# A change to a kernel

A Trainium2 kernel in raw Bass. Each change is traced through the code before it is run; then its result is given, and at the end why.

## The inputs

From the reference program:

~~~python
kernel_name = 'mk_conv_seq_d2_conv_nchw96_r2_13c71b'
~~~

The reference program's inputs, by name, type and shape:

~~~text
x: float32 [16, 48, 32, 32]
L0_conv_fc1_w: float32 [48, 48]
L0_conv_fc1_b: float32 [48]
L0_conv_fc1_s: float32 [48]
L0_conv_fc1_t: float32 [48]
L0_conv_ew: float32 [96, 96]
L0_conv_eb: float32 [96]
L0_conv_es: float32 [96]
L0_conv_et: float32 [96]
L0_conv_fc2_w: float32 [48, 96]
L0_conv_fc2_b: float32 [48]
L0_conv_fc2_s: float32 [48]
L0_conv_fc2_t: float32 [48]
L1_conv_w_f: float32 [192, 96, 3, 3]
L1_conv_b_f: float32 [192]
L1_conv_w_b: float32 [192, 96, 3, 3]
L1_conv_b_b: float32 [192]
L1_conv_w_proj: float32 [48, 96]
L1_conv_gamma: float32 [48]
L1_conv_beta: float32 [48]
~~~

## The kernel

This version passes the check below. Parts that the changes do not touch are left out, as marked.

~~~python
from contextlib import ExitStack
import concourse.bass as bass
from concourse import mybir
F32 = mybir.dt.float32
F32R = mybir.dt.float32r
U16 = mybir.dt.uint16
BF16 = mybir.dt.bfloat16
ALU = mybir.AluOpType
ACT = mybir.ActivationFunctionType
AX_X = mybir.AxisListType.X
P = 128
B, C, H, W = 16, 48, 32, 32
O = 2 * C
WS = 8
NODES = WS * WS
K = 9
KN = K - 1
PAIRS = B // 2
WROWS = H // WS
GROUPS = WROWS * PAIRS
WIN = 2 * (W // WS)
GN = WIN * NODES
HG = GN // 2
CHUNK = 512
CHUNKS = GROUPS * HG // CHUNK
HALF = 64
TOP = HALF + C
# ... lines 28 to 30 left out
SLOT = (W + 1) * B + 2
TAPS = 3
BX = B // 2
NX = BX * W
# ... lines 35 to 38 left out
def build(nc, xs, xrow, w1, ones_sel, col1, jcol, wedge, edge_scale, edge_shift, ident9, w2, col2,
          wl, wp, gb, comb, out):
    y_d = nc.dram_tensor("y_d", [2, 2, C, GROUPS * HG], F32, kind="Internal").ap()
    xn_d = nc.dram_tensor("xn_d", [2, C + 1, GROUPS * HG], F32, kind="Internal").ap()
    idx_d = nc.dram_tensor("idx_d", [GROUPS, WIN, NODES, KN], U16, kind="Internal").ap()
    x1_d = nc.dram_tensor("x1_d", [H, C, B, W], F32, kind="Internal").ap()
    hist_d = nc.dram_tensor("hist_d", [H, 2, C, B, W], F32, kind="Internal").ap()
    with ExitStack() as ctx:
        def sem(name):
            return ctx.enter_context(nc.semaphore(name))
        def sb_in(stack):
            return lambda name, shape, dt: stack.enter_context(nc.sbuf_tensor(name, shape, dt))
        sb = sb_in(ctx)
        with ExitStack() as sx:
            a = sb_in(sx)
# ... lines 54 to 66 stand in the diff
            t1 = a("t1", [P, 2], F32)
            t1_root = a("t1_root", [P, 1], F32)
            y_sq = a("y_sq", [P, 3, CHUNK], F32)
            nrm = a("nrm", [CHUNKS, CHUNK], F32)
            nmax = a("nmax", [CHUNKS, CHUNK], F32)
            nunit = a("nunit", [CHUNKS, CHUNK], F32)
            inv = a("inv", [CHUNKS, CHUNK], F32)
# ... lines 74 to 81 stand in the diff
            we_hi = a("we_hi", [P, 3, O], F32R)
            we_lo = a("we_lo", [P, 3, O], F32R)
            w2_sb = a("w2_sb", [O, C], F32)
            col2_sb = a("col2_sb", [P, 3], F32)
            t2 = a("t2", [P, 2], F32)
            with ExitStack() as s1:
                a = sb_in(s1)
                y_hl = a("y_hl", [P, 2, GN], F32R)
# ... lines 90 to 98 left out
                kl = a("kl", [P, 2, GN], F32)
# ... lines 100 to 109 left out
                minus = a("minus", [P, P], F32R)
                mask_l = a("mask_l", [NODES, 2, NODES], BF16)
                mask_r = a("mask_r", [NODES, Q, NODES], BF16)
        with ExitStack() as s2:
            a = sb_in(s2)
            wp_sb = a("wp_sb", [O, HALF], F32)
            gb_sb = a("gb_sb", [P, 2], F32)
            comb_sb = a("comb_sb", [P, 2, P], F32)
            bst = a("bst", [P, H // 2, 6], F32)
# ... lines 119 to 138 stand in the diff
        p_keys = ctx.enter_context(nc.psum_tensor("p_keys", [P, 512], F32))
        p_out = ctx.enter_context(nc.psum_tensor("p_out", [P, 512], F32))
        p_fc1 = (pz[:, 0], pz[:, 1], pz[:, 2])
        p_nrm = (p_keys, p_out)
        def p_inv(c):
            if c < CHUNKS // 2:
                return p_keys[:, :] if c % 2 else pz[:, 3]
            return pz[:, c % 4]
        p_y = (p_edge[:, 0], p_edge[:, 1])
# ... lines 148 to 160 stand in the diff
        def reg(v, lo, n):
            return slice(v + lo, v + lo + n) if isinstance(v, int) else bass.ds(v + lo, n)
        def later(v, n=1):
            return not isinstance(v, int) or v >= n
        def nth(j, b, k):
            return j * 2 + (b + k), (b + k) % 2, j + (b + k) // 2
        def exists(g):
            return not isinstance(g, int) or 0 <= g < GROUPS
        def turns(engine, turn):
            for b in range(2):
                turn(0, b)
            with engine.Fori(1, GROUPS // 2 - 3) as j:
                for b in range(2):
                    turn(j, b)
            for j in range(GROUPS // 2 - 3, GROUPS // 2):
                for b in range(2):
                    turn(j, b)
        def passed(engine, name):
# ... lines 179 to 194 stand in the diff
            sp.dma_start(col1_sb[:], col1).then_inc(S["consts0"], 16)
            sp.dma_start(sel_sb[:], ones_sel).then_inc(S["sel_here"], 16)
            for s in range(2):
                sp.dma_start(id_raw[HALF * s:HALF * s + HALF], ident9).then_inc(S["own_loaded"], 16)
            for dst, src in ((we_raw, wedge), (we_add, edge_shift)):
                sp.dma_start(dst[0:C], src[0:C]).then_inc(S["consts1"], 16)
                sp.dma_start(dst[C:O + 1], src[HALF:TOP + 1]).then_inc(S["consts1"], 16)
# ... lines 202 to 211 left out
            def store_unit(q):
                sp.wait_ge(S["unit_ready"], q + 1)
                for h in range(2):
                    dst = xn_d[h, C:C + 1].rearrange("o (q c n) -> (o q) c n", q=2, n=CHUNK)[q]
# ... lines 216 to 251 left out
            def store_x1(g, b, n):
                sp.wait_ge(S["x1_sum"], g + 1)
                wr = g // PAIRS
                p = g % PAIRS
                for h in range(2):
                    dst = x1_d[reg(wr * WS, 0, WS), :, reg(p, h * PAIRS, 1)]
# ... lines 258 to 285 left out
            sp.wait_ge(S["xn_stored1"], 32)
# ... lines 287 to 293 left out
            for b in range(4):
                sp.wait_ge(S[f"y_stored{b}"], 32 * (CHUNKS // 4))
# ... lines 296 to 298 left out
            sp.wait_ge(S["xn_stored2"], 32 * (CHUNKS // 2 - 2))
            load_keys(4, 0, 2)
            for c in range(10, CHUNKS):
                store_xn(c)
# ... lines 303 to 348 stand in the diff
                for q, row in ((0, s), (1, s * -1 + (H - 1))):
# ... lines 350 to 364 stand in the diff
                    step(j * 2 + (18 + b), b)
            sp.wait_ge(S["x1r_pads"], 1)
            with sp.Fori(0, 2) as j:
                for b in range(2):
                    i = j * 8 + 4 * b
                    sp.dma_start(x1r[0:C, reg(i, 0, 4)], x1_d[reg(i, H // 2, 4)].rearrange("r c b w -> c r (b w)")) \
# ... lines 371 to 386 left out
        def _(pe):
            pe.wait_ge(S["consts0"], 32)
            def norms(c):
                q, at = c // (CHUNKS // 2), c % (CHUNKS // 2)
# ... lines 391 to 400 left out
            def inverse(c):
                q, at = c // (CHUNKS // 2), c % (CHUNKS // 2)
# ... lines 403 to 413 left out
            def keys(g, b, n):
# ... lines 415 to 419 left out
                for w in range(WIN):
                    lo, at = NODES * w, NODES * (w // 2)
                    mm = pe.matmul(p_keys[HALF * (w % 2):HALF * (w % 2) + HALF, at:at + NODES],
# ... lines 423 to 425 left out
            def edges(g, b, n):
# ... lines 427 to 429 left out
                for t in range(Q):
# ... lines 431 to 434 left out
                    mm = pe.matmul(o, lhs, we_lo[0:O + 1, 0:2].rearrange("p a o -> p (a o)"), start=False, stop=True,
                                   skip_group_check=True)
                mm.then_inc(S["edge_mm"], 1)
            def edges_rest(g, b, n):
                pe.wait_ge(S["ab_high"], g + 1)
                for k in range(2):
                    mm = pe.matmul(p_edge[:, k, 0:4 * O], minus[:],
# ... lines 442 to 444 left out
            def own(g, b, n):
# ... lines 446 to 449 left out
                for h in range(2):
# ... lines 451 to 453 left out
                    mm = pe.matmul(o, we_lo[0:O + 1, 2], rhs, start=False, stop=True)
                mm.then_inc(S["self_mm"], 1)
            def gather(g, t, b):
# ... lines 457 to 461 left out
                for n, (part, which, moving) in enumerate(((ab_hi, 1, onehot[:, b, t]), (ab_lo, 1, onehot[:, b, t]),
                                                           (ab_hi, 0, ident[:]), (ab_lo, 0, ident[:]))):
                    for s in range(2):
                        rows = slice(HALF * s, HALF * s + HALF)
                        mm = pe.matmul(pz[0:O, 2 * (t % 2) + s, :], part[rows, b, t, which], moving[rows],
# ... lines 467 to 489 left out
            for c in range(1, CHUNKS):
                chunk(c)
                norms(c - 1)
                if c == 10:
                    pe.wait_ge(S["edge_w"], 2)
                    edges(0, 0, 0)
                if c == 12:
                    pe.wait_ge(S["masks_set"], 7)
# ... lines 498 to 504 left out
            pe.wait_ge(S["xn_done"], CHUNKS // 2)
# ... lines 506 to 510 left out
            for c in range(12, CHUNKS):
                inverse(c)
            own(0, 0, 0)
            keys(3, 1, 1)
# ... lines 515 to 543 stand in the diff
                if later(i, 2):
                    pe.wait_ge(S["y_kept"], i - 1)
                for q in range(2):
# ... lines 547 to 573 stand in the diff
            for q in range(2):
                mm = pe.matmul(p_comb[:, 4 * q:4 * q + 2], comb_sb[:, q], mv[:, :], start=True, stop=True)
            mm.then_inc(S["comb_mm"], 1)
        @block.scalar
        def _(act):
            parts = (0, 1, 2, 4, 8, 12, CHUNKS)
# ... lines 580 to 583 left out
            act.activation(t1_root[:], col1_sb[:, 1:2], ACT.Sqrt, scale=0.0).then_inc(S["table_here"], 1)
            def chunk(c):
# ... lines 586 to 588 left out
                act.activation(one_row(x_in, c), p_fc1[c % 3], ACT.Identity, bias=t1[:, 1:2],
                               scale=col1_sb[:, 1:2]).then_inc(S["y_ready"], 1)
                act.activation(y_sq[:, c % 3], p_fc1[c % 3], ACT.Square, bias=t1[:, 1:2],
                               scale=col1_sb[:, 1:2]).then_inc(S["y_sq_ready"], 1)
            def roots(q):
                act.wait_ge(S["nrm_done"], CHUNKS // 2 * (q + 1))
# ... lines 595 to 604 left out
            def ab_low(g, b, n):
                act.wait_ge(S["edge_rest"], g + 1)
                act.activation(ab_lo[:, b].rearrange("p (k q) a o -> p k (q a o)", k=2), p_edge[:, :, 0:4 * O],
                               ACT.Copy).then_inc(S["ab_low"], 1)
# ... lines 609 to 613 left out
            def gelu(g, t):
# ... lines 615 to 617 left out
                act.activation(gel[:, t % 2], pz[0:O, 2 * (t % 2):2 * (t % 2) + 2, :], ACT.Gelu) \
                    .then_inc(S["gelus"], 1)
            def fc2_out(g, b, n):
                act.wait_ge(S["fc2_done"], g + 1)
                if later(g):
                    act.wait_ge(S["x1_sum"], g)
                act.activation(side[HALF:TOP], p_out[HALF:TOP, :], ACT.Identity, bias=t2[HALF:TOP, 1:2],
# ... lines 625 to 631 stand in the diff
                        stage(*nth(j, b, k))
                g = nth(j, b, 0)[0]
                gelu(g, 0)
# ... lines 635 to 652 left out
            act.wait_ge(S["t2_ready"], 2)
            self_gelu(0, 0, 0)
            turns(act, turn)
# ... lines 656 to 707 stand in the diff
                    step(j * 2 + (1 + b), 1 - b)
            step(17, 1)
            step(18, 0)
            step(19, 1, projects=True)
            with act.Fori(1, H // 4 - 2) as j:
                for b in range(2):
                    step(j * 2 + (18 + b), b, projects=True)
# ... lines 715 to 721 left out
            with act.Fori(0, H // 2) as i:
                act.activation(one_row(y_sb, i), one_row(y_sb, i), ACT.Relu, bias=st[:, 7:8],
                               scale=st[:, 5:6]).then_inc(S["relus"], 1)
        @block.gpsimd
        def _(pool):
            pool.memset(y_hl[O:P].bitcast(F32), 1.0).then_inc(S["pads_set"], 1)
# ... lines 728 to 734 left out
            for s in range(2):
                rows = slice(32 * s, 32 * s + 32)
# ... lines 737 to 748 left out
            pool.tensor_tensor(we[0:O + 1, 2], we[0:O + 1, 2], we_add[0:O + 1, 0], ALU.add).then_inc(EP, 1)
            pool.wait_ge(EP, 6)
            pool.tensor_copy(we_hi[0:O + 1], we[0:O + 1]).then_inc(S["edge_w"], 1)
            pool.wait_ge(S["edge_w"], 1)
            pool.tensor_tensor(we_lo[0:O + 1], we[0:O + 1], we_hi[0:O + 1].bitcast(F32), ALU.subtract).then_inc(S["edge_w"], 1)
            pool.wait_ge(S["edge_w"], 2)
            for s in range(2):
                rows = slice(HALF * s, HALF * s + HALF)
                for q in range(2):
                    pool.tensor_scalar(minus[rows, NODES * q:NODES * q + NODES], own[rows, :, q],
                                       -1.0 if s == q else 0.0, 1.0, ALU.mult, ALU.mult).then_inc(S["masks_set"], 1)
                pool.wait_ge(S["masks_set"], 2 * s + 2)
            by_use = own[0:NODES].rearrange("p n k -> p k n")
            pool.tensor_scalar(mask_l[:], by_use[:, 0:2], LOWEST, 1.0, ALU.mult, ALU.mult).then_inc(S["masks_set"], 1)
            pool.tensor_copy(mask_r[:], by_use[:, 0:Q]).then_inc(S["masks_set"], 1)
            pool.wait_ge(S["masks_set"], 6)
            pool.tensor_copy(ident[:].rearrange("p (n k) -> p n k", k=KN), own[:, :, 0:KN]).then_inc(S["masks_set"], 1)
            pool.wait_ge(S["masks_set"], 7)
            def pads():
                pool.wait_ge(S["xn_stored0"], 64)
# ... lines 769 to 784 stand in the diff
                if later(n):
                    pool.wait_ge(S[f"x1_stored{b}"], n * 32)
                pool.tensor_tensor(kl[HALF:TOP, b], side[HALF:TOP], kr[HALF:TOP, b], ALU.add) \
# ... lines 788 to 794 stand in the diff
                    pool.wait_ge(S["topk_done"], nth(j, b, 4)[0])
# ... lines 796 to 808 stand in the diff
            dve.tensor_tensor(t1[:, 0:1], col1_sb[:, 0:1], col1_sb[:, 1:2], ALU.mult).then_inc(S["t1_ready"], 1)
            dve.wait_ge(S["t1_ready"], 1)
            dve.tensor_tensor(t1[:, 1:2], t1[:, 0:1], col1_sb[:, 2:3], ALU.add).then_inc(S["t1_ready"], 1)
# ... lines 812 to 819 left out
            def inverses(q):
                dve.wait_ge(S["nrm_ready"], q + 1)
                dve.tensor_scalar(nmax[:], nrm[:], 1e-12, None, ALU.max).then_inc(S["norm_parts"], 1)
                dve.tensor_scalar(nunit[:], nrm[:], 1e12, 1.0, ALU.mult, ALU.min).then_inc(S["norm_parts"], 1)
# ... lines 824 to 856 left out
            def one_hot(g, b, n, half):
# ... lines 858 to 861 left out
                dve.tensor_scalar(onehot[:, b, 2 * half:2 * half + 2], ib[:, b, 2 * half:2 * half + 2],
                                  jcol_sb[:, 0:1], None, ALU.is_equal).then_inc(S["onehots"], 1)
# ... lines 864 to 867 left out
            def maxima(g, b, n, t):
                dve.wait_ge(S["gelus"], g * 4 + (t + 1))
                if t == 0 and later(g, 2):
                    dve.wait_ge(S["fc2_done"], g - 1)
                dst = hmax[:, b, HG * (t // 2):HG * (t // 2) + HG] \
# ... lines 873 to 898 stand in the diff
                maxima(*now, 0)
                on(1, one_hot, 0)
                on(3, topk, 0)
                maxima(*now, 1)
                on(1, one_hot, 1)
                on(3, topk, 1)
# ... lines 905 to 913 stand in the diff
            dve.tensor_tensor(t2[HALF:TOP, 0:1], col2_sb[HALF:TOP, 0:1], col2_sb[HALF:TOP, 1:2], ALU.mult) \
                .then_inc(S["t2_ready"], 1)
            dve.wait_ge(S["t2_ready"], 1)
            dve.tensor_tensor(t2[HALF:TOP, 1:2], t2[HALF:TOP, 0:1], col2_sb[HALF:TOP, 2:3], ALU.add) \
# ... lines 918 to 932 left out
            dve.wait_ge(S["masks_set"], 7)
            for half in range(2):
                one_hot(0, 0, 0, half)
            for c in range(12, CHUNKS):
                normed(c)
# ... lines 938 to 980 stand in the diff
                for b in range(2):
                    step(j * 2 + (1 + b))
            dve.wait_ge(S["consts2"], 48)
            dve.tensor_scalar(wp_sb[:], wp_sb[:], 0.5, None, ALU.mult).then_inc(S["wp_ready"], 1)
            step(17)
            step(18)
# ... lines 987 to 994 left out
            dve.wait_ge(S["y_stats"], H // 2)
# ... lines 996 to 1013 left out
            with dve.Fori(0, H // 4) as j:
                dve.wait_ge(S["relus"], j * 2 + 2)
                for k in range(2):
                    row = one_row(y_sb, j * 2 + k)[0:TOP]
                    dve.tensor_tensor(row, row, one_row(x1r, j * 2 + k)[0:TOP], ALU.add).then_inc(S["summed"], 1)
def kernel(**inputs):
# ... lines 1020 to 1040 left out
    jcol = (np.arange(P, dtype=np.float32) % NODES).reshape(P, 1)
    ewt = f["L0_conv_ew"].T.reshape(2, C, O)
    wedge = z((P, 2, O), np.float32)
    wedge[0:C] = wedge[HALF:TOP] = ewt.transpose(1, 0, 2)
    wedge[TOP, 0] = f["L0_conv_eb"]
    edge_shift = z((P, 2, O), np.float32)
# ... lines 1047 to 1061 stand in the diff
    comb = z((P, 2, P), np.float32)
    for c in range(HALF):
        for q in range(2):
# ... lines 1065 to 1067 left out
    arrays = dict(xs=xs, xrow=xrow, w1=w1, ones_sel=ones_sel, col1=col1, jcol=jcol, wedge=wedge,
                  edge_scale=f["L0_conv_es"], edge_shift=edge_shift, ident9=ident9, w2=w2, col2=col2,
                  wl=wl, wp=wp, gb=gb, comb=comb)
    arrays = {k: np.ascontiguousarray(v) for k, v in arrays.items()}
    nc = bacc.Bacc("TRN2", target_bir_lowering=False, num_devices=1)
    aps = {k: nc.dram_tensor(k, v.shape, F32, kind="ExternalInput").ap()
# ... lines 1074 to 1079 left out
~~~

## The check

Each version is built for the chip and then run in the instruction-level simulator with its race detector on. The run must end, and the outputs must be finite and agree with the reference within bounds. A version can fail by a data race, a semaphore race, a deadlock, NaN or inf, wrong values, a read of memory that it has not written, or a refusal by the build. The simulator fills memory that was never written with NaN and refuses most reads of bytes that still belong to an earlier tile.

## Change 1, to the kernel above

~~~diff
--- before.py
+++ after.py
@@ -54,13 +54,9 @@
             a("before_stage_a", [P, H // 4, SLOT], F32)
             x_in = a("x_in", [P, CHUNKS, CHUNK], F32)
             y3 = a("y3", [P, 4, 2, CHUNK], F32R)
-        xh_hi = sb("xh_hi", [P, H, SLOT], F32R)
-        with ExitStack() as sx:
-            before_middle = sb_in(sx)("before_middle", [P, H // 4, SLOT], F32)
-            middle = sb_in(sx)("middle", [P, H // 2, SLOT], F32)
+        xh = sb("xh", [P, H, SLOT], F32R)
         with ExitStack() as sx:
             a = sb_in(sx)
-            a("before_norms", [P, H // 4, SLOT], F32)
             w1_sb = a("w1_sb", [P, P], F32)
             sel_sb = a("sel_sb", [P, CHUNKS, 2 * CHUNKS], F32)
             col1_sb = a("col1_sb", [P, 3], F32)
@@ -74,8 +70,17 @@
             unit = a("unit", [CHUNKS, 2, CHUNK], F32)
             inv_hl = a("inv_hl", [HALF, CHUNK], F32R)
             pick = a("pick", [HALF, CHUNKS, HALF], F32R)
-        x1r = middle[:, :, 0:B * W]
-        xh_lo = sb("xh_lo", [P, H, SLOT], F32R)
+        with ExitStack() as sx:
+            a = sb_in(sx)
+            wl_raw = a("wl_raw", [P, 3, 2, 2, TAPS, TOP], F32)
+            wl_head = a("wl_head", [P, 2, 2, TAPS, TOP], F32R)
+            wl_rest = a("wl_rest", [P, 2, 2, 2, TAPS, TOP], F32R)
+        x1r = sb("x1r", [P, H // 2, B * W], F32)
+        w_xh = sb("w_xh", [P, 2, 2, 2, TAPS, TOP], F32R)
+        w_e = sb("w_e", [P, 2, 2, TAPS, TOP], F32R)
+        ht = sb("ht", [P, 2, SLOT], F32R)
+        he = sb("he", [P, 2, SLOT], F32R)
+        c2 = sb("c2", [P, 2, B * W], F32)
         with ExitStack() as s01:
             a = sb_in(s01)
             jcol_sb = a("jcol_sb", [P, 1], F32)
@@ -119,20 +124,13 @@
             mv = a("mv", [P, 2], F32)
             st = a("st", [P, 8], F32)
             a("past_edge_weights", [P, 240], F32)
-            with ExitStack() as s2w:
-                wl_raw = sb_in(s2w)("wl_raw", [P, 2, 2, TAPS, TOP], F32)
+            tif = a("tif", [P, 2, B * W], F32)
+            tgo = a("tgo", [P, 2, B * W], F32)
+            cu = a("cu", [P, 2, B * W], F32)
+            cv = a("cv", [P, 2, B * W], F32)
+            tc = a("tc", [P, 2, B * W], F32)
+            h2 = a("h2", [P, 2, B * W], F32)
             hp = a("hp", [O, 2, 2, B * W], F32)
-            wl_hi = a("wl_hi", [P, 2, 2, TAPS, TOP], F32R)
-            wl_lo = a("wl_lo", [P, 2, 2, TAPS, TOP], F32R)
-            h2 = a("h2", [C, 2, 2, NX], F32)
-            ti = a("ti", [P, 2, NX], F32)
-            tf = a("tf", [P, 2, NX], F32)
-            tg = a("tg", [P, 2, NX], F32)
-            to = a("to", [P, 2, NX], F32)
-            cu = a("cu", [P, 2, NX], F32)
-            cv = a("cv", [P, 2, NX], F32)
-            c2 = a("c2", [P, 2, NX], F32)
-            tc = a("tc", [P, 2, NX], F32)
             y_sb = a("y_sb", [P, H // 2, B * W], F32)
         pz = ctx.enter_context(nc.psum_tensor("pz", [P, 4, 512], F32))
         p_edge = ctx.enter_context(nc.psum_tensor("p_edge", [P, 2, 512], F32))
@@ -148,13 +146,14 @@
         p_comb = p_keys
         names = """consts0 sel_here consts1 x_in0 x_in1 x_in2 x_in3 x_in4 x_in5 t1_ready table_here fc1_done y_ready y_sq_ready nrm_done
             y_hi_ready y_split y_stored0 y_stored1 y_stored2 y_stored3 nrm_ready norm_parts nrows_ready unit_ready pick_set t2_ready inv_mm xn_done
-            xn_stored0 xn_stored1 xn_stored2 xn_stored3 zeros_set rows_set pads_set own_loaded edge_parts edge_w masks_set
+            xn_stored0 xn_stored1 xn_stored2 xn_stored3 zeros_set pads_set own_loaded edge_parts edge_w masks_set
             y_loaded0 y_loaded1 x_loaded0 x_loaded1 xres_loaded0 xres_loaded1 keys_done
             topk_parts topk_done idx_stored0 idx_stored1 idx_here onehots edge_mm edge_rest ab_high ab_low
             self_mm self_gel z_done gelus maxed self_maxed fc2_done z2_ready x1_sum x1_hi x1_split
             x1_stored0 x1_stored1 sp_passed dve_passed
-            wl_loaded wl_scaled wl_split scan_init gates tanh_if tanh_go cells cell_parts tanh_c
-            h2_ready h_hi h_lo hist0 hist1 consts2 wp_ready hp_loaded0 hp_loaded1 y_mm y_kept y_stats
+            wl_loaded wl_scaled wl_split wl_moved scan_init gates tanh_if tanh_go cells cell_parts tanh_c
+            pool_passed x_twin00 x_twin01 x_twin10 x_twin11 x_third0 x_third1
+            h2_ready h_edge h_top h_lo hist0 hist1 consts2 wp_ready hp_loaded0 hp_loaded1 y_mm y_kept y_stats
             fold comb_mm stat x1r_pads x1r_loaded relus summed outs""".split()
         S = {n: sem(n) for n in names}
         block = ctx.enter_context(nc.Block())
@@ -179,16 +178,16 @@
             engine.sem_inc(S[name], 1)
         def one_row(t, i):
             return t[:, reg(i, 0, 1)].rearrange("p o n -> p (o n)")
-        def slots(t, g):
+        def slots(first, g):
             wr, p = g // PAIRS, g % PAIRS
-            return t[HALF:TOP, reg(wr * WS, 0, WS), 0:(W + 1) * B] \
+            return xh[first:first + C, reg(wr * WS, 0, WS), 0:(W + 1) * B] \
                 .rearrange("c r (h n) -> c h r n", h=2)[:, :, :, reg(p * (W + 1), 1, W)]
         def by_row(t):
             return t.rearrange("c (h r w) -> c h r w", h=2, w=W)
-        def h_rows(t, row, x):
-            at = (W + 1) * BX * x + 1
-            return t[0:C, reg(row, 0, 1), at:at + (W + 1) * BX] \
-                .rearrange("p o (b w) -> p (o b) w", w=W + 1)[:, :, 0:W]
+        def h_slots(t, first, d):
+            return t[first:first + C, d, 1:1 + (W + 1) * B].rearrange("p (b w) -> p b w", w=W + 1)[:, :, 0:W]
+        def row_of(s, d):
+            return s if d == 0 else s * -1 + (H - 1)
         @block.sync
         def _(sp):
             sp.dma_start(w1_sb[:], w1).then_inc(S["consts0"], 16)
@@ -303,46 +302,58 @@
             load_y(2, 0, 1)
             store_idx(2, 0, 1)
             spread_idx(2, 0, 1)
-            def fill_rows():
-                sp.wait_ge(S["xn_stored3"], 32 * (CHUNKS // 2 + 1))
-                sp.wait_ge(S["zeros_set"], 4)
-                ones = y_hl[O:O + 16].rearrange("p b n -> p (b n)")[:, 0:SLOT].rearrange("p (o n) -> p o n", o=1)
-                sp.dma_start(xh_hi[C:HALF].bitcast(F32), ones.bitcast(F32).to_broadcast([HALF - C, H, SLOT])) \
-                    .then_inc(S["rows_set"], 16)
-                zeros = minus[C:HALF, NODES:P].rearrange("p (o n) -> p o n", o=1).bitcast(F32)
-                sp.wait_ge(S["masks_set"], 7)
-                sp.dma_start(xh_lo[C:HALF].rearrange("p r n -> p (r n)").rearrange("p (o n) -> p o n", n=NODES)
-                             .bitcast(F32), zeros.to_broadcast([HALF - C, H * SLOT // NODES, NODES])) \
-                    .then_inc(S["rows_set"], 16)
             def load_scan_weights():
-                sp.wait_ge(S["self_mm"], GROUPS)
-                sp.wait_ge(S["onehots"], 2 * GROUPS)
                 sp.dma_start(wl_raw[:], wl).then_inc(S["wl_loaded"], 16)
+            def move_scan_weights():
+                sp.wait_ge(S["wl_split"], 4)
+                for k, first, n in ((0, C, HALF - C), (0, TOP, P - TOP), (1, C + 1, 1), (1, TOP, P - TOP)):
+                    sp.dma_start(w_xh[first:first + n, k].bitcast(F32), wl_rest[first:first + n, k].bitcast(F32)) \
+                        .then_inc(S["wl_moved"], 16)
+            def load_twins(s, d, b):
+                row = row_of(s, d)
+                for first, src in ((C, HALF), (TOP, HALF + 16)):
+                    sp.dma_start(xh[first:first + 16, reg(row, 0, 1), 0:SLOT - 1].bitcast(F32),
+                                 xh[src:src + 16, reg(row, 0, 1), 0:SLOT - 1].bitcast(F32)) \
+                        .then_inc(S[f"x_twin{d}{b}"], 16)
+            def load_third(s, d):
+                if later(s):
+                    sp.wait_ge(S["gates"], s * 4 + (2 * d - 2))
+                src = xh[HALF + 32:TOP, reg(row_of(s, d), 0, 1), 0:SLOT - 1].rearrange("p o n -> p (o n)")
+                sp.dma_start(ht[TOP:P, d, 0:SLOT - 1].bitcast(F32), src.bitcast(F32)) \
+                    .then_inc(S[f"x_third{d}"], 16)
             def turn(j, b):
-                if isinstance(j, int) and nth(j, b, 0)[0] == GROUPS - 1:
+                if isinstance(j, int) and nth(j, b, 0)[0] == GROUPS - 6:
                     load_scan_weights()
-                if isinstance(j, int) and nth(j, b, 0)[0] == 1:
-                    fill_rows()
+                if isinstance(j, int) and nth(j, b, 0)[0] == GROUPS - 2:
+                    for s in range(2):
+                        load_twins(s, 0, s)
+                    sp.wait_ge(S["pads_set"], 9)
+                    load_third(0, 0)
                 for k, stage in ((3, load_y), (0, load_xres), (3, store_idx), (-2, store_x1), (5, load_keys),
                                  (3, spread_idx)):
                     if exists(nth(j, b, k)[0]):
                         stage(*nth(j, b, k))
             turns(sp, turn)
             store_x1(GROUPS - 2, 0, GROUPS // 2 - 1)
+            move_scan_weights()
+            sp.wait_ge(S["x1_hi"], GROUPS)
+            for s in range(2):
+                load_twins(s, 1, s)
+            load_third(0, 1)
             store_x1(GROUPS - 1, 1, GROUPS // 2 - 1)
             for b in range(2):
                 sp.wait_ge(S[f"x1_stored{b}"], 32 * (GROUPS // 2))
+            sp.wait_ge(S["x1_split"], GROUPS)
             sp.dma_start(wp_sb[:], wp).then_inc(S["consts2"], 16)
             sp.dma_start(gb_sb[:], gb).then_inc(S["consts2"], 16)
             sp.dma_start(comb_sb[:], comb).then_inc(S["consts2"], 16)
-            def store_h(s, x):
-                sp.wait_ge(S["h2_ready"], s * 4 + (2 * x + 2))
-                for d, row in ((0, s), (1, s * -1 + (H - 1))):
-                    dst = hist_d[reg(row, 0, 1), d, :, BX * x:BX * x + BX].rearrange("o c b w -> (o c) (b w)")
-                    sp.dma_start(dst, h2[:, x, d]).then_inc(S[f"hist{x}"], 16)
+            def store_h(s, d):
+                sp.wait_ge(S["h2_ready"], s * 2 + (d + 1))
+                dst = hist_d[reg(row_of(s, d), 0, 1), d].rearrange("o c b w -> (o c) (b w)")
+                sp.dma_start(dst, h2[0:C, d]).then_inc(S[f"hist{d}"], 16)
             def load_h(s, b):
-                for x in range(2):
-                    sp.wait_ge(S[f"hist{x}"], s * 32 + 32)
+                for d in range(2):
+                    sp.wait_ge(S[f"hist{d}"], s * 16 + 16)
                     passed(sp, "sp_passed")
                 if later(s, H // 2 + 2):
                     sp.wait_ge(S["y_mm"], s - (H // 2 + 1))
@@ -350,15 +361,22 @@
                     sp.dma_start(hp[:, b, q], hist_d[reg(row, 0, 1)].rearrange("o d c b w -> (o d c) (b w)")) \
                         .then_inc(S[f"hp_loaded{b}"], 16)
             def step(s, b):
-                for x in range(2):
-                    store_h(s, x)
+                for d in range(2):
+                    if not isinstance(s, int) or s + 1 < H:
+                        load_third(s + 1, d)
+                    if not isinstance(s, int) or s + 2 < H:
+                        load_twins(s + 2, d, b)
+                    store_h(s, d)
                 if later(s, H // 2 + 1):
                     load_h(s - 1, 1 - b)
             step(0, 0)
             with sp.Fori(0, H // 4) as j:
                 for b in range(2):
-                    for x in range(2):
-                        store_h(j * 2 + (1 + b), x)
+                    s = j * 2 + (1 + b)
+                    for d in range(2):
+                        load_third(s + 1, d)
+                        load_twins(s + 2, d, 1 - b)
+                        store_h(s, d)
             step(17, 1)
             with sp.Fori(0, H // 4 - 4) as j:
                 for b in range(2):
@@ -515,29 +533,35 @@
             pe.wait_ge(S["xn_done"], CHUNKS)
             turns(pe, turn)
             fc2(GROUPS - 1, 1, GROUPS // 2 - 1)
-            pe.wait_ge(S["x1_split"], GROUPS)
-            pe.wait_ge(S["zeros_set"], 8)
-            pe.wait_ge(S["rows_set"], 32)
-            pe.wait_ge(S["wl_split"], 2)
-            def gates(s, x):
+            def x_part(s, d, b, n):
+                if later(s):
+                    pe.wait_ge(S["tanh_if"], s * 2 + (d - 1))
+                pe.wait_ge(S[f"x_twin{d}{b}"], n * 32 + 32)
                 for m in range(2):
-                    if later(s):
-                        pe.wait_ge(S["tanh_go" if m else "tanh_if"], s * 8 + (4 * x - 4))
-                    for d in range(2):
-                        if m == 0 and later(s):
-                            pe.wait_ge(S["h_hi"], s * 4 + (2 * x + d - 3))
-                        row = s if d == 0 else s * -1 + (H - 1)
-                        o = pz[0:TOP, 2 * x + m, NX * d:NX * d + NX]
-                        n = 0
-                        for src, wgt in ((xh_hi, wl_hi), (xh_hi, wl_lo), (xh_lo, wl_hi)):
-                            if n == 6 and m == 0 and later(s):
-                                pe.wait_ge(S["h_lo"], s * 4 + (2 * x + d - 3))
-                            for t in range(TAPS):
-                                at = (W + 1) * BX * x + t
-                                rhs = src[0:TOP, reg(row, 0, 1), at:at + (W + 1) * BX] \
-                                    .rearrange("p o (b w) -> p (o b) w", w=W + 1)[:, :, 0:W]
-                                mm = pe.matmul(o, wgt[0:TOP, d, m, t], rhs, start=(n == 0), stop=(n == 8))
-                                n += 1
+                    if m and later(s):
+                        pe.wait_ge(S["tanh_go"], s * 2 + (d - 1))
+                    for t in range(TAPS):
+                        rhs = xh[:, reg(row_of(s, d), 0, 1), t:t + (W + 1) * B] \
+                            .rearrange("p o (b w) -> p (o b) w", w=W + 1)[:, :, 0:W]
+                        pe.matmul(pz[0:TOP, 2 * d + m, :], w_xh[:, 0, d, m, t], rhs, start=(t == 0), stop=False)
+            def h_part(s, d):
+                if later(s):
+                    pe.wait_ge(S["h_top"], s * 2 + (d - 1))
+                    pe.wait_ge(S["h_edge"], s * 2 + (d - 1))
+                def moving(t, rows, k):
+                    return t[rows, d, k:k + (W + 1) * B].rearrange("p (b w) -> p b w", w=W + 1)[:, :, 0:W]
+                for t in range(TAPS):
+                    for m, src in ((0, ht), (1, he)):
+                        rows = slice(HALF * m, HALF * m + C)
+                        pe.matmul(pz[0:TOP, 2 * d + m, :], w_e[rows, d, m, t], moving(src, rows, t),
+                                  start=False, stop=False)
+                if later(s):
+                    pe.wait_ge(S["h_lo"], s * 2 + (d - 1))
+                pe.wait_ge(S[f"x_third{d}"], s * 16 + 16)
+                for m in range(2):
+                    for t in range(TAPS):
+                        mm = pe.matmul(pz[0:TOP, 2 * d + m, :], w_xh[:, 1, d, m, t], moving(ht, slice(0, P), t),
+                                       start=False, stop=(t == TAPS - 1))
                     mm.then_inc(S["gates"], 1)
             def project(i, b, n):
                 pe.wait_ge(S[f"hp_loaded{b}"], n * 32 + 32)
@@ -547,27 +571,45 @@
                     mm = pe.matmul(p_y[b][HALF * q:HALF * q + HALF, :], wp_sb[:, :], hp[:, b, q],
                                    start=True, stop=True)
                 mm.then_inc(S["y_mm"], 1)
-            def step(s, b):
-                for x in range(2):
-                    gates(s, x)
+            def step(s, b, n):
+                h_part(s, 0)
+                x_part(s, 1, b, n)
+                h_part(s, 1)
+                if not isinstance(s, int) or s + 1 < H:
+                    x_part(s + 1, 0, 1 - b, n + b)
                 if later(s, H // 2 + 2):
                     project(s - (H // 2 + 2), b, (s - (H // 2 + 2)) // 2)
-            step(0, 0)
+            pe.wait_ge(S["gelus"], 4 * GROUPS)
+            pe.wait_ge(S["wl_split"], 4)
+            pe.wait_ge(S["wl_moved"], 64)
+            pe.wait_ge(S["zeros_set"], 2)
+            x_part(0, 0, 0, 0)
+            h_part(0, 0)
+            pe.wait_ge(S["x1_split"], GROUPS)
+            x_part(0, 1, 0, 0)
+            h_part(0, 1)
+            x_part(1, 0, 1, 0)
             with pe.Fori(0, H // 4) as j:
                 for b in range(2):
-                    for x in range(2):
-                        gates(j * 2 + (1 + b), x)
-            step(17, 1)
+                    s = j * 2 + (1 + b)
+                    h_part(s, 0)
+                    x_part(s, 1, 1 - b, j + b)
+                    h_part(s, 1)
+                    x_part(s + 1, 0, b, j + 1)
+            step(17, 1, 8)
             pe.wait_ge(S["wp_ready"], 1)
-            step(18, 0)
-            step(19, 1)
+            step(18, 0, 9)
+            step(19, 1, 9)
             with pe.Fori(1, H // 4 - 2) as j:
                 for b in range(2):
-                    for x in range(2):
-                        gates(j * 2 + (18 + b), x)
+                    s = j * 2 + (18 + b)
+                    h_part(s, 0)
+                    x_part(s, 1, b, j + 9)
+                    h_part(s, 1)
+                    x_part(s + 1, 0, 1 - b, j + (9 + b))
                     project(j * 2 + b, b, j)
-            step(30, 0)
-            step(31, 1)
+            step(30, 0, 15)
+            step(31, 1, 15)
             project(14, 0, 7)
             project(15, 1, 7)
             pe.wait_ge(S["fold"], 1)
@@ -625,7 +667,7 @@
                                scale=col2_sb[HALF:TOP, 1:2]).then_inc(S["z2_ready"], 1)
             def x1_high(g, b, n):
                 act.wait_ge(S["x1_sum"], g + 1)
-                act.activation(slots(xh_hi, g), by_row(kl[HALF:TOP, b]), ACT.Copy).then_inc(S["x1_hi"], 1)
+                act.activation(slots(HALF, g), by_row(kl[HALF:TOP, b]), ACT.Copy).then_inc(S["x1_hi"], 1)
             def turn(j, b):
                 def on(k, stage):
                     if exists(nth(j, b, k)[0]):
@@ -656,52 +698,41 @@
             x1_high(GROUPS - 2, 0, GROUPS // 2 - 1)
             fc2_out(GROUPS - 1, 1, GROUPS // 2 - 1)
             x1_high(GROUPS - 1, 1, GROUPS // 2 - 1)
-            act.wait_ge(S["scan_init"], 4)
-            def tanh_gate(s, x, m, d, dst, at):
-                act.activation(dst[HALF * d:HALF * d + C, x],
-                               pz[at:at + C, 2 * x + m, NX * d:NX * d + NX], ACT.Tanh) \
-                    .then_inc(S["tanh_go" if m else "tanh_if"], 1)
-            def gate_i(s, x):
-                act.wait_ge(S["gates"], s * 4 + (2 * x + 1))
+            def tanh_i_f(s, d):
+                act.wait_ge(S["gates"], s * 4 + (2 * d + 1))
                 if later(s):
-                    act.wait_ge(S["cell_parts"], s * 2 + (x - 1))
-                for d in range(2):
-                    tanh_gate(s, x, 0, d, ti, 0)
-            def gate_f(s, x):
-                for d in range(2):
-                    tanh_gate(s, x, 0, d, tf, HALF)
-            def gates_g_o(s, x):
-                act.wait_ge(S["gates"], s * 4 + (2 * x + 2))
+                    act.wait_ge(S["cell_parts"], s * 2 + (d - 1))
+                act.activation(tif[0:TOP, d], pz[0:TOP, 2 * d, :], ACT.Tanh).then_inc(S["tanh_if"], 1)
+            def tanh_g_o(s, d):
+                act.wait_ge(S["gates"], s * 4 + (2 * d + 2))
                 if later(s):
-                    act.wait_ge(S["h2_ready"], s * 4 + (2 * x - 2))
-                for d in range(2):
-                    tanh_gate(s, x, 1, d, tg, 0)
-                for d in range(2):
-                    tanh_gate(s, x, 1, d, to, HALF)
+                    act.wait_ge(S["h2_ready"], s * 2 + (d - 1))
+                act.activation(tgo[0:TOP, d], pz[0:TOP, 2 * d + 1, :], ACT.Tanh).then_inc(S["tanh_go"], 1)
+            def tanh_cell(s, d):
+                act.wait_ge(S["cells"], s * 2 + (d + 1))
+                act.activation(tc[HALF:TOP, d], c2[HALF:TOP, d], ACT.Tanh, scale=0.5).then_inc(S["tanh_c"], 1)
+            def h_edge(s, d):
+                act.wait_ge(S["h2_ready"], s * 2 + (d + 1))
+                act.activation(h_slots(he, HALF, d), h2[0:C, d].rearrange("p (b w) -> p b w", w=W), ACT.Copy) \
+                    .then_inc(S["h_edge"], 1)
             def keep(i, b):
                 act.wait_ge(S["y_mm"], i + 1)
                 act.activation(one_row(y_sb, i), p_y[b], ACT.Copy).then_inc(S["y_kept"], 1)
             def step(s, b, projects=False):
-                for x in range(2):
-                    gates_g_o(s, x)
-                    act.wait_ge(S["cells"], s * 2 + (x + 1))
-                    act.activation(tc[0:TOP, x], c2[0:TOP, x], ACT.Tanh, scale=0.5).then_inc(S["tanh_c"], 1)
-                    more = x == 0 or not (isinstance(s, int) and s == H - 1)
-                    following = (s, 1) if x == 0 else (s + 1, 0)
-                    if more:
-                        gate_i(*following)
-                    for d, row in ((0, s + 1), (1, s * -1 + (H - 2))):
-                        if isinstance(s, int) and s == H - 1:
-                            break
-                        act.wait_ge(S["h2_ready"], s * 4 + (2 * x + d + 1))
-                        act.activation(h_rows(xh_hi, row, x), h2[:, x, d].rearrange("p (b w) -> p b w", w=W),
-                                       ACT.Copy).then_inc(S["h_hi"], 1)
-                    if more:
-                        gate_f(*following)
-                    if x == 0 and projects:
+                for d in range(2):
+                    tanh_g_o(s, d)
+                    if d == 0 and later(s):
+                        h_edge(s - 1, 1)
+                    if d == 1 and (not isinstance(s, int) or s + 1 < H):
+                        h_edge(s, 0)
+                    tanh_cell(s, d)
+                    if d == 0:
+                        tanh_i_f(s, 1)
+                    elif not isinstance(s, int) or s + 1 < H:
+                        tanh_i_f(s + 1, 0)
+                    if d == 0 and projects:
                         keep(s - (H // 2 + 3), 1 - b)
-            gate_i(0, 0)
-            gate_f(0, 0)
+            tanh_i_f(0, 0)
             step(0, 0)
             with act.Fori(0, H // 4) as j:
                 for b in range(2):
@@ -769,16 +800,42 @@
                 pool.wait_ge(S["xn_stored1"], 32)
                 pool.wait_ge(S["xn_stored2"], 32 * (CHUNKS // 2 - 2))
                 pool.wait_ge(S["xn_stored3"], 32 * (CHUNKS // 2 + 1))
-                n = 0
-                for part in (slice(0, HALF), slice(HALF, P)):
-                    for t in (xh_hi, xh_lo):
-                        pool.memset(t[part, :, 0:(W + 1) * B + 1:W + 1].bitcast(F32), 0.0).then_inc(S["zeros_set"], 1)
-                        n += 1
-                    pool.wait_ge(S["zeros_set"], n)
-                for t in (xh_hi, xh_lo):
-                    for row in (0, H - 1):
-                        pool.memset(t[0:C, row].bitcast(F32), 0.0).then_inc(S["zeros_set"], 1)
-                pool.wait_ge(S["zeros_set"], 8)
+                for n, part in enumerate((slice(0, HALF), slice(HALF, P))):
+                    pool.memset(xh[part, :, 0:(W + 1) * B + 1:W + 1].bitcast(F32), 0.0).then_inc(S["zeros_set"], 1)
+                    pool.wait_ge(S["zeros_set"], n + 1)
+            def scan_state():
+                for k, (t, rows, v) in enumerate(((ht, slice(32, HALF), 1.0), (ht, slice(0, C), 0.0),
+                                                  (ht, slice(HALF, TOP), 0.0), (he, slice(HALF, TOP), 0.0))):
+                    pool.memset(t[rows].bitcast(F32), v).then_inc(S["pads_set"], 1)
+                    pool.wait_ge(S["pads_set"], 5 + k)
+                pool.memset(c2[HALF:P], 0.0).then_inc(S["pads_set"], 1)
+                pool.wait_ge(S["pads_set"], 9)
+            def scan_weights(part):
+                def scaled(ap, n):
+                    pool.tensor_scalar(ap, ap, 0.5, 1.0, ALU.mult, ALU.mult).then_inc(S["wl_scaled"], 1)
+                    pool.wait_ge(S["wl_scaled"], n)
+                pool.wait_ge(S["x1_sum"], GROUPS - 5 + part)
+                if part == 0:
+                    pool.wait_ge(S["wl_loaded"], 16)
+                    for k in range(3):
+                        scaled(wl_raw[:, k, :, 0], 2 * k + 1)
+                        scaled(wl_raw[:, k, :, 1, :, HALF:TOP], 2 * k + 2)
+                elif part == 1:
+                    scaled(wl_raw[0:C, 1], 7)
+                    scaled(wl_raw[HALF:TOP, 1], 8)
+                    scaled(wl_raw[:, 2], 9)
+                elif part == 2:
+                    pool.tensor_copy(wl_head[:], wl_raw[:, 2]).then_inc(S["wl_split"], 1)
+                    pool.tensor_copy(w_xh[:], wl_raw[:, 0:2]).then_inc(S["wl_split"], 1)
+                    pool.wait_ge(S["wl_split"], 2)
+                elif part == 3:
+                    pool.tensor_tensor(w_e[:], wl_raw[:, 2], wl_head[:].bitcast(F32), ALU.subtract) \
+                        .then_inc(S["wl_split"], 1)
+                    pool.wait_ge(S["wl_split"], 3)
+                else:
+                    pool.tensor_tensor(wl_rest[:], wl_raw[:, 0:2], w_xh[:].bitcast(F32), ALU.subtract) \
+                        .then_inc(S["wl_split"], 1)
+                    pool.wait_ge(S["wl_split"], 4)
             def residual(g, b, n):
                 pool.wait_ge(S["z2_ready"], g + 1)
                 pool.wait_ge(S[f"xres_loaded{b}"], n * 16 + 16)
@@ -788,7 +845,7 @@
                     .then_inc(S["x1_sum"], 1)
             def x1_low(g, b, n):
                 pool.wait_ge(S["x1_hi"], g + 1)
-                pool.tensor_tensor(slots(xh_lo, g), by_row(kl[HALF:TOP, b]), slots(xh_hi, g).bitcast(F32),
+                pool.tensor_tensor(slots(0, g), by_row(kl[HALF:TOP, b]), slots(HALF, g).bitcast(F32),
                                    ALU.subtract).then_inc(S["x1_split"], 1)
             def turn(j, b):
                 if exists(nth(j, b, 3)[0]):
@@ -796,13 +853,31 @@
                 for k, stage in ((-2, x1_low), (-1, residual)):
                     if exists(nth(j, b, k)[0]):
                         stage(*nth(j, b, k))
+                if isinstance(j, int) and GROUPS - 5 <= nth(j, b, 0)[0]:
+                    scan_weights(nth(j, b, 0)[0] - (GROUPS - 5))
+            scan_state()
             pads()
             turns(pool, turn)
             x1_low(GROUPS - 2, 0, GROUPS // 2 - 1)
             residual(GROUPS - 1, 1, GROUPS // 2 - 1)
             x1_low(GROUPS - 1, 1, GROUPS // 2 - 1)
-            pool.wait_ge(S["gates"], 4 * (3 * H // 4 + 1))
+            def h_parts(s, d):
+                pool.wait_ge(S["h2_ready"], s * 2 + (d + 1))
+                passed(pool, "pool_passed")
+                pool.tensor_copy(h_slots(ht, 0, d), h2[0:C, d].rearrange("p (b w) -> p b w", w=W)) \
+                    .then_inc(S["h_top"], 1)
+                pool.wait_ge(S["h_top"], s * 2 + (d + 1))
+                pool.tensor_tensor(h_slots(ht, HALF, d), h2[0:C, d].rearrange("p (b w) -> p b w", w=W),
+                                   h_slots(ht, 0, d).bitcast(F32), ALU.subtract).then_inc(S["h_lo"], 1)
+            for d in range(2):
+                h_parts(0, d)
+            pool.wait_ge(S["wl_moved"], 64)
             pool.memset(x1r[32:HALF], 0.0).then_inc(S["x1r_pads"], 1)
+            pool.wait_ge(S["x1r_pads"], 1)
+            with pool.Fori(0, H // 2 - 1) as j:
+                for b in range(2):
+                    for d in range(2):
+                        h_parts(j * 2 + (1 + b), d)
         @block.vector
         def _(dve):
             dve.wait_ge(S["consts0"], 32)
@@ -873,26 +948,8 @@
                     .rearrange("p (r w c) -> p w r c", r=WS, c=WS)[:, 2 * (t % 2):2 * (t % 2) + 2]
                 dve.tensor_reduce(dst, gel[:, t % 2].rearrange("p w (r c k) -> p w r c k", r=WS, k=KN),
                                   AX_X, ALU.max).then_inc(S["maxed"], 1)
-            def scan_weights(part):
-                if part == 0:
-                    dve.wait_ge(S["wl_loaded"], 16)
-                    n = 0
-                    for aps in ([wl_raw[:, d, 0] for d in range(2)],
-                                [wl_raw[:, d, 1, :, HALF:TOP] for d in range(2)],
-                                [wl_raw[0:C, d] for d in range(2)]):
-                        for ap in aps:
-                            dve.tensor_scalar(ap, ap, 0.5, None, ALU.mult).then_inc(S["wl_scaled"], 1)
-                            n += 1
-                        dve.wait_ge(S["wl_scaled"], n)
-                elif part == 1:
-                    dve.tensor_copy(wl_hi[:], wl_raw[:]).then_inc(S["wl_split"], 1)
-                else:
-                    dve.wait_ge(S["wl_split"], 1)
-                    dve.tensor_tensor(wl_lo[:], wl_raw[:], wl_hi[:].bitcast(F32), ALU.subtract) \
-                        .then_inc(S["wl_split"], 1)
             def turn(j, b):
                 now = nth(j, b, 0)
-                last = not exists(nth(j, b, 1)[0])
                 def on(k, stage, *part):
                     if exists(nth(j, b, k)[0]):
                         stage(*nth(j, b, k), *part)
@@ -905,9 +962,6 @@
                 maxima(*now, 2)
                 maxima(*now, 3)
                 self_max(*now)
-                if last:
-                    for part in range(3):
-                        scan_weights(part)
             for c in range(10):
                 chunk(c)
             dve.wait_ge(S["consts1"], 8 * 16)
@@ -938,43 +992,33 @@
             for part in range(2):
                 topk(2, 0, 1, part)
             turns(dve, turn)
-            for b in range(2):
-                dve.wait_ge(S[f"x1_stored{b}"], 32 * (GROUPS // 2))
-            dve.wait_ge(S["x1_split"], GROUPS)
-            for t in (ti, tf, tg, c2):
-                dve.memset(t[:], 0.0).then_inc(S["scan_init"], 1)
-            dve.wait_ge(S["scan_init"], 4)
-            def cell(s, x, last=False):
-                dve.wait_ge(S["tanh_if"], s * 8 + (4 * x + 4))
+            def cell(s, d):
+                dve.wait_ge(S["tanh_if"], s * 2 + (d + 1))
                 if later(s):
-                    dve.wait_ge(S["cells"], s * 2 + (x - 1))
-                dve.scalar_tensor_tensor(cu[0:TOP, x], tf[0:TOP, x], 1.0, c2[0:TOP, x], ALU.add, ALU.mult)
-                dve.wait_ge(S["tanh_go"], s * 8 + (4 * x + 2))
-                dve.scalar_tensor_tensor(cv[0:TOP, x], ti[0:TOP, x], 1.0, tg[0:TOP, x], ALU.add, ALU.mult) \
+                    dve.wait_ge(S["cells"], s * 2 + (d - 1))
+                else:
+                    dve.wait_ge(S["pads_set"], 9)
+                dve.scalar_tensor_tensor(cu[HALF:TOP, d], tif[HALF:TOP, d], 1.0, c2[HALF:TOP, d], ALU.add, ALU.mult)
+                dve.wait_ge(S["tanh_go"], s * 2 + (d + 1))
+                dve.scalar_tensor_tensor(cv[HALF:TOP, d], tif[0:C, d], 1.0, tgo[0:C, d], ALU.add, ALU.mult) \
                     .then_inc(S["cell_parts"], 1)
-                dve.wait_ge(S["cell_parts"], s * 2 + (x + 1))
-                dve.scalar_tensor_tensor(c2[0:TOP, x], cu[0:TOP, x], 0.5, cv[0:TOP, x], ALU.mult, ALU.add) \
+                dve.wait_ge(S["cell_parts"], s * 2 + (d + 1))
+                dve.scalar_tensor_tensor(c2[HALF:TOP, d], cu[HALF:TOP, d], 0.5, cv[HALF:TOP, d], ALU.mult, ALU.add) \
                     .then_inc(S["cells"], 1)
-                dve.wait_ge(S["tanh_c"], s * 2 + (x + 1))
+                dve.wait_ge(S["tanh_c"], s * 2 + (d + 1))
                 if later(s):
-                    dve.wait_ge(S[f"hist{x}"], s * 32)
-                for d in range(2):
-                    at = HALF * d
-                    dve.scalar_tensor_tensor(h2[:, x, d], to[at:at + C, x], 1.0, tc[at:at + C, x],
-                                             ALU.add, ALU.mult).then_inc(S["h2_ready"], 1)
-                if last:
-                    return
-                for d, row in ((0, s + 1), (1, s * -1 + (H - 2))):
-                    dve.wait_ge(S["h_hi"], s * 4 + (2 * x + d + 1))
-                    dve.tensor_tensor(h_rows(xh_lo, row, x), h2[:, x, d].rearrange("p (b w) -> p b w", w=W),
-                                      h_rows(xh_hi, row, x).bitcast(F32), ALU.subtract).then_inc(S["h_lo"], 1)
+                    dve.wait_ge(S[f"hist{d}"], s * 16)
+                    dve.wait_ge(S["h_edge"], s * 2 + (d - 1))
+                    dve.wait_ge(S["h_lo"], s * 2 + (d - 1))
+                dve.scalar_tensor_tensor(h2[0:C, d], tgo[HALF:TOP, d], 1.0, tc[HALF:TOP, d], ALU.add, ALU.mult) \
+                    .then_inc(S["h2_ready"], 1)
             def stats(i):
                 dve.wait_ge(S["y_kept"], i + 1)
                 dve.bn_stats(one_row(bst, i), one_row(y_sb, i)).then_inc(S["y_stats"], 1)
             def step(s, projects=False):
-                for x in range(2):
-                    cell(s, x, last=isinstance(s, int) and s == H - 1)
-                    if x == 1 and projects:
+                for d in range(2):
+                    cell(s, d)
+                    if d == 1 and projects:
                         stats(s - (H // 2 + 3))
             step(0)
             with dve.Fori(0, H // 4) as j:
@@ -1047,15 +1091,20 @@
     edge_shift[TOP, 0] = f["L0_conv_et"]
     ident9 = np.repeat(np.eye(NODES, dtype=np.float32), K, axis=1)
     w2 = np.ascontiguousarray(f["L0_conv_fc2_w"].T)
-    wl = z((P, 2, 2, TAPS, TOP), np.float32)
+    wl = z((P, 3, 2, 2, TAPS, TOP), np.float32)
     for d, (wn, bn) in enumerate((("L1_conv_w_f", "L1_conv_b_f"), ("L1_conv_w_b", "L1_conv_b_b"))):
         mid = f[wn][:, :, 1, :].reshape(4, C, 2, C, TAPS)
         for gate in range(4):
             m, at = gate // 2, HALF * (gate % 2)
-            t = mid[gate].transpose(1, 2, 3, 0)
-            wl[HALF:TOP, d, m, :, at:at + C] = t[0]
-            wl[0:C, d, m, :, at:at + C] = t[1]
-            wl[C, d, m, 1, at:at + C] = f[bn].reshape(4, C)[gate]
+            wx, wh = mid[gate].transpose(1, 2, 3, 0)
+            cols = slice(at, at + C)
+            wl[0:C, 0, d, m, :, cols] = wl[HALF:TOP, 0, d, m, :, cols] = wx
+            wl[C:HALF, 0, d, m, :, cols] = wx[0:16]
+            wl[TOP:P, 0, d, m, :, cols] = wx[16:32]
+            wl[TOP:P, 1, d, m, :, cols] = wx[32:48]
+            for k in (1, 2):
+                wl[0:C, k, d, m, :, cols] = wl[HALF:TOP, k, d, m, :, cols] = wh
+            wl[C:C + 2, 1, d, m, 1, cols] = f[bn].reshape(4, C)[gate]
     wp = z((O, HALF), np.float32)
     wp[:, 0:C] = f["L1_conv_w_proj"].T
     gb = halves(np.stack([f["L1_conv_gamma"], f["L1_conv_beta"]], 1))
~~~

### Trace

1. Hunks in order, no judgement.
- Memory: `xh_hi`/`xh_lo` become one `xh`. `x1r`, `w_xh`, `w_e`, `ht`, `he`, `c2` follow it, over the norms block and over a `wl_raw`/`wl_head`/`wl_rest` block. Phase s2 gets `tif`, `tgo`, `cu`, `cv`, `tc`, `h2` of 4096 B each.
- Semaphores: `rows_set` and `h_hi` go. `wl_moved`, `pool_passed`, `x_twin{d}{b}`, `x_third{d}`, `h_edge`, `h_top` come.
- Helpers: `slots(first, g)`, `h_slots`, `row_of`.
- SP: `fill_rows` goes. `move_scan_weights`, `load_twins`, `load_third` come, and `store_h` is per direction.
- PE: `gates` splits into `x_part` and `h_part`, on banks `pz[2d+m]`.
- ACT: one tanh per gate pair, plus `h_edge`.
- Pool: `scan_state`, `scan_weights`, `h_parts`.
- DVE: scan weights and scan memsets go, and `cell` works per direction.
- Host: `wl` gains a dimension of 3.

2. Space. One k of weights is 2·2·3·112·4 = 5376 B. The block is 16128 + 5376 + 10752 = 32256 B, and `x1r` is 16·512·4 = 32768 B, so the block stays inside `x1r`. The norms block (512 + 2048 + 6144 + 8192 + 4096 + 2048 + 4096, plus small ones, about 27 KiB) stays inside too. The early memsets of `ht`, `he`, `c2` therefore touch nothing of it. `xh` plus the rest is 129312 B against 135680 before, and s2 also shrinks.

3. Is `wl_raw` loaded over live norms data? The load comes at g = 26. SP has by then waited on `x1_sum` for store 23. That follows fc2 on PE, and so every `inverse(c)` before the turns. The overlap is ordered.

4. Is the weight arithmetic right? `xh` rows 64:112 hold x high and 0:48 x low, both against the rounded wx. Rows 48:64 and 112:128 hold twins of channels 0:16 and 16:32. Their weights are replaced from `wl_rest` by `(0, C, ...)` and `(0, TOP, ...)`. Channels 32:48 reach `ht[TOP:P]` against `(1, TOP, ...)`. Row C carries the rounded bias, and C+1 its rest, against ones. The h rows get 0.5 through `scaled(..., 7..9)`. All products are present. PE waits for `wl_moved` 64 = 4·16.

5. Are `ht`/`he` filled before the first read? `ht` rows 0:112 and `he` 64:112 are memset, and `ht[TOP:P]` comes by `load_third`. The highest column read is 2 + 15·33 + 31 = 528, and the copy covers 0..528. The count `pads_set` 5..9 presumes four earlier increments, which lines left out would show.

6. PSUM. Within `h_part`, the row tile at 0 writes only bank 2d and the one at 64 only bank 2d+1. The full-height matmuls follow. `x_part(s,d)` waits for `tanh_if` ≥ 2s+d-1, which is exactly tanh (s-1,d), and likewise `tanh_go`. Starting a new group with `start=(t == 0)` follows the read of the old one.

7. Early s2 writes over `kl`: ACT and DVE no longer wait for `x1_stored`. `side` and `kr` are covered, since ACT's `x1_high(31)` waits for `x1_sum` 32. Whether `kl` lies under `tc` depends on omitted declarations, so nothing rests on this.

8. Scan semaphores. Step 0: gates 1, 2 for d=0 and 3, 4 for d=1. `load_third(1,0)` waits for 2 and `load_third(1,1)` for 4, so `ht[TOP:P,d]` is rewritten only after its readers. PE loop j=0, b=0: s=1, waits `x_twin11` ≥ 32, then `x_part(2,0,0,1)` waits `x_twin00` ≥ 64. Last steps: s=31, n=15, `x_twin11` ≥ 512. Parities and counts agree. The next increments on one of these semaphores come only after PE has passed the previous wait, so no wait is met by a mixture.

9. Who else uses the bytes that `load_twins` writes? It writes in place into `xh[C:HALF]` and `xh[TOP:P]` of row `row_of(s, d)`. Both directions share `xh`, so each row is written twice, once as s = r and once as s = 31 - r. What separates the second write from the first direction's reads near the middle?

10. Take SP step 14, inside its first Fori (j=6, b=1). For d=1, `load_third(15, 1)` waits `gates` ≥ 15·4 + 0 = 60, that is, the end of `h_part(14, 1)`. Then `load_twins(16, 1, 0)` writes row 31 - 16 = 15, partitions 48:64 and 112:128. PE in the same trip runs `h_part(s, 1)` with s=14 and then `x_part(s + 1, 0, b, j + 1)`, that is `x_part(15, 0)`. It reads `xh[:, row 15]` on all 128 partitions. Its waits are `tanh_if` ≥ 29, `x_twin01` ≥ 256 and `tanh_go` ≥ 29. None concerns the new DMA, and SP needs nothing later than gate 60 before issuing it. The write and the read are unordered.

11. The mirror case: SP step 14, d=0, waits `gates` ≥ 58 and issues `load_twins(16, 0, 0)` into row 16. PE reads row 16 in `x_part(15, 1)`, after `h_part(15, 0)`. That waits for `x_twin11` ≥ 256, not the `x_twin00` increments of this load. `x_third0` ≥ 256 counts a DMA issued before it, and the Trainium skill's DMA page says only a completion semaphore orders DMAs. So this read also has a concurrent writer.

12. Do these two writers also meet each other? Row 16's earlier load, `load_twins(15, 1, 1)`, was issued in SP step 13. SP never waits for `x_twin11` itself, and PE consumes that count only in `x_part(15, 1)`, after gate 58. So DMA and DMA write the same bytes unordered too. Equal values would leave the numbers right, but the accesses still conflict.

13. Remaining engines. `h_parts` on pool rewrites `ht` after `h2_ready`, which follows both gate matmuls of that step. `h_edge` rewrites `he` likewise. `h2` is protected by `hist`, `h_edge` and `h_lo`. The cell operands taken from different partition starts lie in quadrants 0 and 2: `cv` reads `tif[0:C]` and `tgo[0:C]`, both at 0, and the others read pairs at 64. So no instruction mixes start quadrants on its two inputs. These places close.

14. Weighing. Arithmetic, space and counts hold where printed. The mid-scan crossing of the two directions has no wait that closes it, on fixed rows 15 and 16, on every run. The forecast is a data race on `xh` between the twin DMAs and PE's `x_part`.

Verdict before the run: it fails with a data race (chance of passing: 17 in 100).

### Result

The version failed with a data race.

~~~text
RaceCondition: Single-core race (core 0)
WRITE(xh) without proper synchronization with prior op WRITE(xh) that updates x_twin11 to 240, but this WRITE only waited on x_twin11 >= 224. Both are SDMA packets (numbered per (queue, engine) ring, over the whole run, in the order their producers registered them): prior is packets on HWDGE queue of SP (qSPDynamicHW) engines 0,1,2,3,4,5,6,7,8,9,10,11,12,13,14,15 (#496 on engine 0); current is packets on HWDGE queue of SP (qSPDynamicHW) engines 0,1,2,3,4,5,6,7,8,9,10,11,12,13,14,15 (#500 on engine 0): same ring (engine 0), but no packet from #496 up to (not including) #500 carries DMB or WB, a [cut]
Prior Instruction I-590 :  SP DMACopy out=[dt.float32@xh_set:R[SP_tmp_582][[16960, 16], [1, 529]]] in=[dt.float32@xh_set:R[SP_tmp_588][[16960, 16], [1, 529]]] queue=qSPDynamicHW mode=Copy oob_is_err=True cce_op=AluOpType.bypass single_packet=False ant_dge_precooked=False  update:S[x_twin11]+=16
Current Instruction I-646 :  SP DMACopy out=[dt.float32@xh_set:R[SP_tmp_638][[16960, 16], [1, 529]]] in=[dt.float32@xh_set:R[SP_tmp_644][[16960, 16], [1, 529]]] queue=qSPDynamicHW mode=Copy oob_is_err=True cce_op=AluOpType.bypass single_packet=False ant_dge_precooked=False  update:S[x_twin00]+=16
~~~

## Trying a fix

Step 12 found this write pair. The prior DMA, raising `x_twin11` to 240, is the first of `load_twins(15, 1, 1)`; the current one, on `x_twin00`, belongs to `load_twins(16, 0, 0)`. Both write row 16; steps 10 and 11 name the PE reads that must also finish first.

~~~diff
--- before.py
+++ after.py
@@ -365,5 +365,5 @@
                     if not isinstance(s, int) or s + 1 < H:
                         load_third(s + 1, d)
-                    if not isinstance(s, int) or s + 2 < H:
+                    if not isinstance(s, int) or s + 2 < H and s != H // 2 - 2:
                         load_twins(s + 2, d, b)
                     store_h(s, d)
@@ -371,5 +371,5 @@
                     load_h(s - 1, 1 - b)
             step(0, 0)
-            with sp.Fori(0, H // 4) as j:
+            with sp.Fori(0, H // 4 - 2) as j:
                 for b in range(2):
                     s = j * 2 + (1 + b)
@@ -378,4 +378,9 @@
                         load_twins(s + 2, d, 1 - b)
                         store_h(s, d)
+            for s in range(H // 2 - 3, H // 2 + 1):
+                step(s, s % 2)
+                if s == H // 2 - 1:
+                    for d in range(2):
+                        load_twins(s + 1, d, 1 - s % 2)
             step(17, 1)
             with sp.Fori(0, H // 4 - 4) as j:
~~~

Both loads for scan step 16 now follow `gates` >= 64 in SP step 15, after PE waited for the old twins and read rows 15 and 16. Loads for 17 onward rewrite rows already read. Steps 13 to 16 are unrolled with unchanged counts. PE waits before `x_part(16, 0)`, but the stores of step 15 need only gates up to 64, so no cycle arises. A fault later in the run, hidden so far, remains the main risk. Chance of passing: 82 in 100.

The patched version passed the check.

The run confirms that deferring the two `load_twins` calls for scan step 16 closes the reported pair and lets the check pass; the patched version was not run on a chip. It cures the fault: `gates` ≥ 64 orders PE's reads and the earlier writes before them. It gives up the two-step prefetch for step 16 alone. Every row is still loaded twice.

## Why change 1 failed

The rule that decides the case is in the message and on the Trainium skill's DMA page: sharing a queue or ring does not order a DMA's write after an earlier DMA's write; a wait for the earlier one's completion semaphore, direct or through another engine, does.

Before the change, `fill_rows` filled the partitions `C:HALF` of `xh_hi` and `xh_lo` once, and PE waited for `rows_set` ≥ 32 before the scan. No DMA rewrote them while the scan ran.

On a chip the second load copies the same unchanged source over equal bytes, and PE awaits the first load of each row. By the code the values should survive, so likely only the checker objects (not run).

The trace in hindsight. The forecast of a data race on `xh` was right. Step 12 decided it, and it also saw that equal values would leave the numbers right. Steps 9 to 11 led there; their 58, 60, 29 and 256 hold when recounted, as do the 129312 B and 32256 B sums of step 2. Step 14 named only the DMA against PE's `x_part`, while the message names DMA against DMA; both pairs come from the repeated load, and the patched version keeps that load but orders both. Its passing also settles within the check the doubts of step 5 (the earlier `pads_set` increments) and step 7 (`kl` and the early writes), both of which rested on left-out lines.

To carry over. When two directions of a scan come to share one buffer whose rows are filled by DMA, list the trips in which both touch one row around the crossing, and check that the second load is ordered, directly or through another engine's waits, after the first load's completion and after its readers.
